# Expert x tiles transposed by 32x32 blocks on VectorE instead of TensorE, with matching quarter loads and reordered gate/up weights

A Trainium2 kernel in raw Bass, reviewed for correctness before it was run.

## The reference

~~~python
import numpy as np
import jax
import jax.numpy as jnp
def _softmax(x, axis=-1):
    return jax.nn.softmax(x, axis=axis)
def _gelu(x):
    return jax.nn.gelu(x, approximate=True)
def _silu(x):
    return jax.nn.silu(x)
def _sigmoid(x):
    return jax.nn.sigmoid(x)
def _layernorm(x, axis=-1, eps=1e-05):
    m = jnp.mean(x, axis=axis, keepdims=True)
    v = jnp.var(x, axis=axis, keepdims=True)
    return (x - m) / jnp.sqrt(v + eps)
def _scatter_add(tgt, idx, src, axis=0):
    return tgt.at[idx].add(src)
def _segment_sum(src, seg, n):
    return jax.ops.segment_sum(src, seg, n)
kernel_name = 'mk_seq_postln_d1_jaxref_r4_554610'
def setup_inputs(seed: int=0):
    np.random.seed(seed)
    _w = jnp.asarray
    def _L0_attn_setup():
        import jax, jax.numpy as jnp
        import numpy as np
        NUM_HEADS = 16
        ROPE_BASE = 10000.0
        QK_GAIN_INIT = 12.0
        EPS = 1e-06
        ROPE_MASK = jnp.asarray(np.tile([1.0, 0.0], NUM_HEADS // 2), dtype=jnp.float32)
        def _rope_cos_sin(seqlen, head_dim, dtype):
            half = head_dim // 2
            inv_freq = ROPE_BASE ** (-jnp.arange(0, half, dtype=jnp.float32) / half)
            theta = jnp.arange(seqlen, dtype=jnp.float32)[:, None] * inv_freq[None, :]
            return (jnp.cos(theta).astype(dtype), jnp.sin(theta).astype(dtype))
        def _apply_rope(t, cos, sin):
            d2 = t.shape[-1] // 2
            t1, t2 = (t[..., :d2], t[..., d2:])
            c = cos[None, :, None, :]
            s = sin[None, :, None, :]
            return jnp.concatenate([t1 * c - t2 * s, t1 * s + t2 * c], axis=-1)
        def _unit_norm(t):
            return t * jax.lax.rsqrt(jnp.sum(t * t, axis=-1, keepdims=True) + EPS)
        key = jax.random.key(seed)
        k0, k1, k2 = jax.random.split(key, 3)
        B, S, Dm = (2, 512, 512)
        x = jax.random.normal(k0, (B, S, Dm), dtype=jnp.float32)
        w_qkv = jax.random.normal(k1, (Dm, 3 * Dm), dtype=jnp.float32) * Dm ** (-0.5)
        w_out = jax.random.normal(k2, (Dm, Dm), dtype=jnp.float32) * Dm ** (-0.5)
        q_gain = jnp.full((NUM_HEADS,), QK_GAIN_INIT, dtype=jnp.float32)
        return {'x': x, 'w_qkv': w_qkv, 'w_out': w_out, 'q_gain': q_gain}
    _L0_attn_in = _L0_attn_setup()
    def _L0_ffn_setup():
        import jax, jax.numpy as jnp
        import numpy as np
        B, S, D = (4, 128, 512)
        E, K, H = (8, 2, 352)
        HS = 2 * 352
        ALPHA = 0.001
        W_SCALE = 0.02
        def _moe_forward(hidden_states, gate_w, w_gate, w_up, w_down, sw_gate, sw_up, sw_down):
            b, s, d = hidden_states.shape
            x = hidden_states.reshape(-1, d)
            T = x.shape[0]
            logits = x @ gate_w
            scores = jax.nn.softmax(logits, axis=-1)
            topk_w, topk_idx = jax.lax.top_k(scores, K)
            mask = jax.nn.one_hot(topk_idx, E, dtype=scores.dtype).sum(axis=1)
            ce = mask.mean(axis=0)
            Pi = scores.mean(axis=0)
            aux_loss = (Pi * ce * E).sum() * ALPHA
            comb = jnp.zeros((T, E), dtype=x.dtype)
            comb = comb.at[jnp.arange(T)[:, None], topk_idx].add(topk_w)
            g = jax.nn.silu(jnp.einsum('td,edh->teh', x, w_gate)) * jnp.einsum('td,edh->teh', x, w_up)
            routed = jnp.einsum('teh,ehd,te->td', g, w_down, comb)
            shared = jax.nn.silu(x @ sw_gate) * (x @ sw_up) @ sw_down
            out = (routed + shared).reshape(b, s, d)
            return (out, aux_loss)
        key = jax.random.key(seed)
        ks = jax.random.split(key, 8)
        rn = lambda k, sh: jax.random.normal(k, sh, dtype=jnp.float32)
        return {'hidden_states': rn(ks[0], (B, S, D)), 'gate_w': rn(ks[1], (D, E)) * W_SCALE, 'w_gate': rn(ks[2], (E, D, H)) * W_SCALE, 'w_up': rn(ks[3], (E, D, H)) * W_SCALE, 'w_down': rn(ks[4], (E, H, D)) * W_SCALE, 'sw_gate': rn(ks[5], (D, HS)) * W_SCALE, 'sw_up': rn(ks[6], (D, HS)) * W_SCALE, 'sw_down': rn(ks[7], (HS, D)) * W_SCALE}
    _L0_ffn_in = _L0_ffn_setup()
    _d = {'L0_attn_x': _L0_attn_in['x'], 'L0_attn_w_qkv': _L0_attn_in['w_qkv'], 'L0_attn_w_out': _L0_attn_in['w_out'], 'L0_attn_q_gain': _L0_attn_in['q_gain'], 'L0_ffn_gate_w': _L0_ffn_in['gate_w'], 'L0_ffn_w_gate': _L0_ffn_in['w_gate'], 'L0_ffn_w_up': _L0_ffn_in['w_up'], 'L0_ffn_w_down': _L0_ffn_in['w_down'], 'L0_ffn_sw_gate': _L0_ffn_in['sw_gate'], 'L0_ffn_sw_up': _L0_ffn_in['sw_up'], 'L0_ffn_sw_down': _L0_ffn_in['sw_down']}
    _x0 = _d['L0_attn_x']
    _d['L0_attn_x'] = jax.random.normal(jax.random.fold_in(jax.random.key(seed), 1), (1, 2048, 512), dtype=_x0.dtype)
    del _x0
    return _d
def reference(L0_attn_x, L0_attn_w_qkv, L0_attn_w_out, L0_attn_q_gain, L0_ffn_gate_w, L0_ffn_w_gate, L0_ffn_w_up, L0_ffn_w_down, L0_ffn_sw_gate, L0_ffn_sw_up, L0_ffn_sw_down):
    def _L0_attn_ref(x, w_qkv, w_out, q_gain):
        import jax, jax.numpy as jnp
        import numpy as np
        NUM_HEADS = 16
        ROPE_BASE = 10000.0
        QK_GAIN_INIT = 12.0
        EPS = 1e-06
        ROPE_MASK = jnp.asarray(np.tile([1.0, 0.0], NUM_HEADS // 2), dtype=jnp.float32)
        def _rope_cos_sin(seqlen, head_dim, dtype):
            half = head_dim // 2
            inv_freq = ROPE_BASE ** (-jnp.arange(0, half, dtype=jnp.float32) / half)
            theta = jnp.arange(seqlen, dtype=jnp.float32)[:, None] * inv_freq[None, :]
            return (jnp.cos(theta).astype(dtype), jnp.sin(theta).astype(dtype))
        def _apply_rope(t, cos, sin):
            d2 = t.shape[-1] // 2
            t1, t2 = (t[..., :d2], t[..., d2:])
            c = cos[None, :, None, :]
            s = sin[None, :, None, :]
            return jnp.concatenate([t1 * c - t2 * s, t1 * s + t2 * c], axis=-1)
        def _unit_norm(t):
            return t * jax.lax.rsqrt(jnp.sum(t * t, axis=-1, keepdims=True) + EPS)
        B, S, Dm = x.shape
        H = NUM_HEADS
        D = Dm // H
        qkv = (x @ w_qkv).reshape(B, S, 3, H, D)
        q, k, v = (qkv[:, :, 0], qkv[:, :, 1], qkv[:, :, 2])
        q = _unit_norm(q)
        k = _unit_norm(k)
        cos, sin = _rope_cos_sin(S, D, x.dtype)
        m = ROPE_MASK[None, None, :, None]
        q = m * _apply_rope(q, cos, sin) + (1.0 - m) * q
        k = m * _apply_rope(k, cos, sin) + (1.0 - m) * k
        logits = jnp.einsum('bshd,bthd->bhst', q, k) * q_gain[None, :, None, None]
        causal = jnp.tril(jnp.ones((S, S), dtype=bool))
        logits = jnp.where(causal[None, None], logits, jnp.finfo(logits.dtype).min)
        attn = jax.nn.softmax(logits, axis=-1)
        y = jnp.einsum('bhst,bthd->bshd', attn, v).reshape(B, S, Dm)
        return y @ w_out
    def _L0_ffn_ref(hidden_states, gate_w, w_gate, w_up, w_down, sw_gate, sw_up, sw_down):
        import jax, jax.numpy as jnp
        import numpy as np
        B, S, D = (4, 128, 512)
        E, K, H = (8, 2, 352)
        HS = 2 * 352
        ALPHA = 0.001
        W_SCALE = 0.02
        def _moe_forward(hidden_states, gate_w, w_gate, w_up, w_down, sw_gate, sw_up, sw_down):
            b, s, d = hidden_states.shape
            x = hidden_states.reshape(-1, d)
            T = x.shape[0]
            logits = x @ gate_w
            scores = jax.nn.softmax(logits, axis=-1)
            topk_w, topk_idx = jax.lax.top_k(scores, K)
            mask = jax.nn.one_hot(topk_idx, E, dtype=scores.dtype).sum(axis=1)
            ce = mask.mean(axis=0)
            Pi = scores.mean(axis=0)
            aux_loss = (Pi * ce * E).sum() * ALPHA
            comb = jnp.zeros((T, E), dtype=x.dtype)
            comb = comb.at[jnp.arange(T)[:, None], topk_idx].add(topk_w)
            g = jax.nn.silu(jnp.einsum('td,edh->teh', x, w_gate)) * jnp.einsum('td,edh->teh', x, w_up)
            routed = jnp.einsum('teh,ehd,te->td', g, w_down, comb)
            shared = jax.nn.silu(x @ sw_gate) * (x @ sw_up) @ sw_down
            out = (routed + shared).reshape(b, s, d)
            return (out, aux_loss)
        out, _aux = _moe_forward(hidden_states, gate_w, w_gate, w_up, w_down, sw_gate, sw_up, sw_down)
        return out
    x = L0_attn_x
    x = _layernorm(x + _L0_attn_ref(x, L0_attn_w_qkv, L0_attn_w_out, L0_attn_q_gain), axis=-1)
    x = _layernorm(x + _L0_ffn_ref(x, L0_ffn_gate_w, L0_ffn_w_gate, L0_ffn_w_up, L0_ffn_w_down, L0_ffn_sw_gate, L0_ffn_sw_up, L0_ffn_sw_down), axis=-1)
    return x
_drawn_inputs = setup_inputs
def setup_inputs(seed=0):
    import zlib
    import numpy as np
    out = dict(_drawn_inputs(seed))
    spreads = {'L0_attn_q_gain': (12.0, 0.2)}
    factors = {'L0_ffn_gate_w': 5.569,
     'L0_ffn_w_gate': 4.955,
     'L0_ffn_w_up': 4.85,
     'L0_ffn_w_down': 4.837,
     'L0_ffn_sw_gate': 3.861,
     'L0_ffn_sw_up': 3.774,
     'L0_ffn_sw_down': 3.781}
    for name, (base, spread) in spreads.items():
        noise = np.random.default_rng([zlib.crc32(name.encode()), seed]).standard_normal(out[name].shape)
        drawn = base * np.exp(spread * noise) if base else spread * noise
        out[name] = jnp.asarray(drawn.astype(out[name].dtype))
    for name, factor in factors.items():
        out[name] = (out[name] * factor).astype(out[name].dtype)
    return out
~~~

## The kernel before

This version passed the check below.

Parts that the change does not touch are left out, as marked.

~~~python
from contextlib import ExitStack
import numpy as np
import concourse.bass as bass
import concourse.mybir as mybir
F32 = mybir.dt.float32
F32R = mybir.dt.float32r
BF16 = mybir.dt.bfloat16
I32 = mybir.dt.int32
U32 = mybir.dt.uint32
ALU = mybir.AluOpType
ACT = mybir.ActivationFunctionType
AX = mybir.AxisListType.X
P = 128
T, D = 2048, 512
NT, KC = T // P, D // P
HEADS, HD = 16, 32
HG = 4
NG = HEADS // HG
CH = 512
NC, TPC = T // CH, CH // P
E, TOPK, FH, FS = 8, 2, 352, 704
MAX_TILES = TOPK * T // P + E - 1
UNIT_EPS, LN_EPS = 1e-6, 1e-5
RSQRT_GUESS = float(0x5F3759DF)
EXP_SAFE = 80.0
MASKED = -1.0e30
STEP_AT = [0, 4, 12, 24, 40]
SUMS_INSIDE = 11
SLOTS = STEP_AT[-1]
PROJECT_AT = {(0, 0): -15, (0, 1): -14, (0, 2): -13, (0, 3): -12, (1, 0): -9, (1, 1): -7, (1, 2): -4, (1, 3): -3,
              (2, 0): 1, (2, 1): 2, (2, 2): 3, (2, 3): 5, (3, 0): 8, (3, 1): 9, (3, 2): 10, (3, 3): 11}
NORMALISE_AT = {(0, 0): -12, (1, 0): -4, (2, 0): 4, (3, 0): 11}
ROTATE_AT = {(0, 0): -11, (1, 0): -3, (2, 0): 6, (3, 0): 13}
TURN_AT = {(0, 0): -8, (0, 1): -5, (1, 0): 1, (1, 1): 3, (2, 0): 8, (2, 1): 13, (3, 0): 16, (3, 1): 23}
STACK_AT = {(0, 0): -4, (0, 1): -2, (1, 0): 2, (1, 1): 4, (2, 0): 10, (2, 1): 15, (3, 0): 16, (3, 1): 31}
PROJECT_FIRST = {(3, 0): 8, (3, 1): 9, (3, 2): 10, (3, 3): 11}
NORMALISE_FIRST = {(2, 0): 2, (3, 0): 11}
ROTATE_FIRST = {(2, 0): 6, (3, 0): 14}
TURN_FIRST = {(1, 1): 0, (2, 0): 8, (2, 1): 13, (3, 0): 16, (3, 1): 24}
STACK_FIRST = {(1, 0): 2, (1, 1): 4, (2, 0): 10, (2, 1): 14, (3, 0): 16, (3, 1): 28}
LOAD_W_AT = 18
SPLIT_W_AT = 23
SPLIT_WO_AT = [25, 26, 28, 33, 39]
ORDER = [[0, 2, 3, 1],
# ... lines 45 to 47 left out
DIRECT = {0, 1, 2, 3, 4, 12, 16, 23, 24, 33, 37, 38, 39}
DIRECT_LAST = {0, 1, 2, 3, 5, 12, 13, 22, 24, 31, 32, 33, 38}
ADDING = [i for i in range(NC) if any(n not in DIRECT for n in range(STEP_AT[i], STEP_AT[i + 1]))]
MASK_BY_PRODUCT = {7, 20, 21, 22, 38, 39}
EARLY = 3 * TPC
LATE_X_AT = {1: [12], 2: [13], 3: [14], 5: [15]}
X_UNITS = [[0], [1], [2], [3]] + [[t, t + 1] for t in range(TPC, NT, 2)]
OPENING = [("p", n) for n in range(9)] + [("t", 0), ("p", 9), ("t", 1), ("p", 10), ("p", 11), ("t", 2)]
OPENING_HIGH = [("x", 0), ("x", 1), ("x", 2), ("p", 0), ("x", 3), ("p", 1), ("x", 4), ("x", 5), ("p", 2), ("x", 6), ("x", 7),
                ("p", 3), ("p", 4), ("x", 8), ("p", 5), ("x", 9), ("p", 6), ("x", 10), ("p", 7), ("x", 11),
                ("t", 0), ("t", 1), ("p", 8), ("p", 9), ("p", 10), ("p", 11), ("t", 2)]
OPENING_LOW = [("x", 0), ("w", 0), ("x", 1), ("x", 2), ("x", 3), ("x", 4), ("x", 5), ("x", 6), ("x", 7), ("shift", 0), ("norm", 0),
               ("x", 8), ("rotate", 0), ("x", 9), ("x", 10), ("t", 0), ("x", 11), ("t", 1), ("norm", 1), ("rotate", 1), ("t", 2)]
FILL_AT = [3, 5, 6, 9, 10, 14, 20, 21, 22, 23, 25, 28, 30]
# ... lines 62 to 79 left out
PROJECT, NORMALISE, ROTATE = (PROJECT_AT, PROJECT_FIRST), (NORMALISE_AT, NORMALISE_FIRST), (ROTATE_AT, ROTATE_FIRST)
TURN, STACK = (TURN_AT, TURN_FIRST), (STACK_AT, STACK_FIRST)
# ... lines 82 to 88 left out
def build(nc, x, x_across, w_qkv, w_out, q_gain, gate_w, w_gate, w_up, w_down, sw_gate, sw_up, sw_down,
          rope_cos, rope_sin, numbers, out):
    with ExitStack() as ctx:
        def sem(name):
            return ctx.enter_context(nc.semaphore(name))
        BASE = -(-nc.sbuf_base // 32) * 32
        TOP = 229344
# ... lines 96 to 135 left out
        scores = ctx.enter_context(nc.psum_tensor("scores", [P, 2, 2, CH], F32))
        bank = [ctx.enter_context(nc.psum_tensor(f"bank{n}", [P, CH], F32)) for n in range(4)]
        y_ps, sums_ps, qkv_ps, turn_ps = bank
        y_dram = nc.dram_tensor("y_scratch", [NG, P, T], F32, kind="Internal").ap()
        turn_dram = nc.dram_tensor("turn_scratch", [NC, 2, 2, P, CH], F32, kind="Internal").ap()
# ... lines 141 to 175 left out
        GATE, UP, DOWN = 0, 2 * KC * FH, 4 * KC * FH
        SLOT = 4 * KC * FH + 6 * D
        FIRST_H, SECOND_H = 2 * P + P // 2, 3 * P
        MIXED = P // 2
# ... lines 180 to 242 left out
        HC = [(0, P), (P, P), (2 * P, FH - 2 * P)]
        xs_dram = nc.dram_tensor("x_sorted", [MAX_TILES * P, D], F32, kind="Internal").ap()
        ys_dram = nc.dram_tensor("y_sorted", [MAX_TILES * P, D], F32, kind="Internal").ap()
        half_dram = nc.dram_tensor("first_half", [T, D], F32, kind="Internal").ap()
# ... lines 247 to 262 left out
        UNDERWAY = 3
# ... lines 264 to 289 left out
        LOTS = E + 2
        PIECES = 3
        RAW_AT = [0, KC * FH, 2 * KC * FH]
# ... lines 293 to 348 left out
        def load_piece(sp, lot, piece):
# ... lines 350 to 357 left out
            if piece < 2:
                sp.dma_start(to[:, 0:KC * n].rearrange("p (k n) -> p k n", k=KC), src.rearrange("(k p) n -> p k n", p=P)).then_inc(ffn_loaded[piece], 16)
            else:
                sp.dma_start(to[:, 0:2 * D].rearrange("p (k n) -> p k n", k=2), src[0:2 * P].rearrange("(k p) n -> p k n", p=P)).then_inc(ffn_loaded[piece], 16)
                p0 = MIXED if lot == 0 else 0
                sp.dma_start(to[p0:p0 + src.shape[0] - 2 * P, 2 * D:3 * D], src[2 * P:]).then_inc(ffn_loaded[piece], 16)
        def tail_sync(sp):
            for n in range(2):
# ... lines 366 to 388 left out
            for t in range(TPC, 2 * TPC):
                store_half(t)
            sp.wait_ge(router_steps, R_STEPS)
            load_piece(sp, 1, 2)
            wait_scattered(sp, SCATTER_ORDER[-1])
            for piece in range(PIECES):
                load_piece(sp, 2, piece)
            for n in range(2):
                sp.wait_ge(half_stored[n], 16 * STASHED // 2)
            sp.wait_ge(xs_first_loaded[1], 16)
            for c in range(STASHED // TPC):
                wait_scattered(sp, c)
                for t in range(TPC * c, TPC * (c + 1)):
                    sp.dma_start(x1[:, t], half_dram[t * P:(t + 1) * P, :]).then_inc(half_loaded, 16)
            for lot in range(3, LOTS):
                for piece in range(PIECES):
                    load_piece(sp, lot, piece)
            for t in list(range(NT - TPC)) + [NT - 2, NT - TPC, NT - 1]:
                if t <= NT - TPC:
# ... lines 408 to 412 left out
        def tail_tensor(pe):
# ... lines 414 to 433 left out
            pe_shared(pe, 0)
            pe.wait_ge(product_done, 3 * NC)
            pe.sem_inc(tile_done, 1)
            each_tile(pe, pe_tile)
            pe_shared(pe, 1)
        def each_tile(engine, step):
            for j in range(3):
                step(engine, j, (j + 1) // 2, j % 2)
            pairs = (MAX_TILES - 7) // 2
            with engine.Fori(0, pairs) as pair:
                for odd in range(2):
                    step(engine, 2 * pair + (3 + odd), pair + 2, 1 - odd)
            for j in range(3 + 2 * pairs, MAX_TILES + 1):
                step(engine, j, (j + 1) // 2, j % 2)
        def is_tile(j):
            return not isinstance(j, int) or j < MAX_TILES
        def has_last(j):
            return not isinstance(j, int) or j > 0
        def has_next(j):
            return not isinstance(j, int) or j + 1 < MAX_TILES
        def pe_tile(pe, j, half, odd):
            if isinstance(j, int) and j == 0:
                slot = slot_of(1)
                pe.wait_ge(ffn_low, PIECES)
                pe.wait_ge(xt_high, 1)
                pe.wait_ge(xt_low, 1)
                turn_x_tile(pe, 1, half, 1)
                tile_product(gate_tile, slot, GATE, j).then_inc(tile_gated, 1)
            elif is_tile(j):
                if isinstance(j, int) and j == 1:
                    pe.wait_ge(router_steps, R_STEPS)
                needs = pe.value_load(tile_needs[0:1, bass.ds(j, 1)], min_val=1, max_val=PIECES * LOTS)
                slot = pe.value_load(tile_slot[0:1, bass.ds(j, 1)], min_val=0, max_val=1)
                pe.wait_ge(ffn_low, needs)
                pe.wait_ge(xt_high, j + 1)
                pe.wait_ge(xt_low, j + 1)
                if has_last(j):
                    pe.wait_ge(tile_silu, j)
                    pe.wait_ge(tile_hidden, j)
                tile_product(gate_tile, slot, GATE, j).then_inc(tile_gated, 1)
            if has_last(j):
                pe.wait_ge(tile_hidden, j)
                if not isinstance(j, int) or j > 1:
                    pe.wait_ge(ht_low, j - 1)
                for k, (k0, kn) in enumerate(HC):
                    mm = nc.tensor.transpose(ht_ps[0:kn, k * P:(k + 1) * P], hidden[:, k0:k0 + kn], ident[:])
                mm.then_inc(hid_turned, 1)
            first = isinstance(j, int) and j == 0
            if is_tile(j):
                tile_product(up_tile, slot, UP, j).then_inc(tile_upped, 1)
            if has_next(j) and not first:
                turn_x_tile(pe, j + 1, half, 1 - odd)
            if has_last(j) and is_tile(j):
                pe_tile_down(pe, j)
        def pe_tile_down(pe, j):
            if isinstance(j, int) and j == 1:
                slot_before = slot_of(1)
                pe.wait_ge(down_read, NT)
            else:
                slot_before = pe.value_load(tile_slot[0:1, bass.ds(j - 1, 1)], min_val=0, max_val=1)
            pe.wait_ge(ht_high, j)
            pe.wait_ge(ht_low, j)
            if not isinstance(j, int) or j > 1:
                pe.wait_ge(tile_copied, j - 1)
            for m, (hs, low) in enumerate(((ht_h, 0), (ht_l, 0), (ht_h, 1))):
# ... lines 499 to 501 left out
            mm.then_inc(tile_done, 1)
        def xt_of(i):
            return (xt_second_h, xt_second_l) if isinstance(i, int) and i == 1 else (xt_h, xt_l)
        def tile_product(to, slot, first, j):
            high, low_part = xt_of(j)
            for m, (xs, low) in enumerate(((high, 0), (low_part, 0), (high, 1))):
                for k in range(KC):
                    mm = nc.tensor.matmul(to[:, 0:FH], xs[:, k, :], moving(slot, first + (low * KC + k) * FH, FH),
                                          start=(m == 0 and k == 0), stop=(m == 2 and k == KC - 1))
            return mm
        def turn_x_tile(pe, i, half, odd):
            second = isinstance(i, int) and i == 1
            if isinstance(i, int) and i < 2:
                pe.wait_ge(xs_first_loaded[i], 16)
            else:
                pe.wait_ge(xs_loaded[odd], 16 * half)
            if not isinstance(i, int) or i:
                pe.wait_ge(xt_low, i)
            else:
                pe.wait_ge(product_done, 3 * NC)
            for k in range(KC):
                mm = nc.tensor.transpose(xt_ps[:, k * P:(k + 1) * P], (x_second if second else x_tile[odd])[:, k * P:(k + 1) * P], ident[:])
            mm.then_inc(xs_turned, 1)
        def pe_turn_x1(pe, s):
            pe.wait_ge(x1_ready, s + 1)
            if s >= 2:
                pe.wait_ge(x1T_low, s - 1)
            for k in range(KC):
                mm = nc.tensor.transpose(x1T_ps[s % 2][:, k * P:(k + 1) * P], x1[:, s, k * P:(k + 1) * P], ident[:])
            mm.then_inc(x1_turned, 1)
        def pe_parts(pe, c):
            pe.wait_ge(x1T_high, TPC * (c + 1))
# ... lines 534 to 541 left out
        def pe_logits(pe, c):
            pe.wait_ge(part_copied, c + 1)
            for tt in range(TPC):
                t = TPC * c + tt
                mm = nc.tensor.transpose(logits_ps[:, 2 * E * t:2 * E * (t + 1)], part[:, c % 2, tt * P:(tt + 1) * P], ident[0:2 * E, 0:2 * E])
            mm.then_inc(logits_done, 1)
        def act_copy_parts(act, c):
            act.wait_ge(part_done, c + 1)
            if c >= 2:
                act.wait_ge(logits_done, c - 1)
            nc.scalar.copy(part[:, c % 2], part_ps[0:2 * E, :]).then_inc(part_copied, 1)
        def moving(slot, first, n, rows_=P):
            return ffn_w[0:rows_, bass.ds(slot, 1), first:first + n].rearrange("p a n -> p (a n)")
        def pe_shared(pe, half):
# ... lines 556 to 559 left out
            for c in range(NC + 1):
                for hc, (p0, p1) in enumerate(shared_chunks(half)):
                    b = half * NC + c
                    if c < NC:
                        n = b * 3 + hc
                        if n >= 2:
                            pe.wait_ge(product_done, n - 1)
                        for which in range(1 if p0 else 2):
                            if half == 1 and c == 0 and hc == 0:
# ... lines 569 to 592 left out
                            if half == 0 and NC * (c - 1) + tt == TOTALS_AFTER:
                                pe_totals(pe)
                            if half == 0 and NC * (c - 1) + tt == COUNT_AFTER:
                                pe_count(pe)
                    if hc == 0 and c == NC:
                        for tt in range(2):
                            pe_shared_down(pe, half, slot, c - 1, tt, range(2))
                        for tt in range(2):
                            pe_shared_down(pe, half, slot, c - 1, tt, range(2, 3))
                        if half == 0:
                            turn_x_tile(pe, 0, 0, 0)
                        for tt in range(2, TPC):
                            pe_shared_down(pe, half, slot, c - 1, tt, range(3))
        def pe_shared_down(pe, half, slot, c, tt, parts):
            b = half * NC + c
            n = NC * b + tt
            if parts[0] == 0 and n >= 2:
                pe.wait_ge(down_read, n - 1)
            pe.wait_ge(hid_high, 3 * b + parts[-1] + 1)
            pe.wait_ge(hid_low, 3 * b + parts[-1] + 1)
# ... lines 613 to 629 left out
        def act_split_y(act, t):
# ... lines 631 to 633 left out
            if t >= 2:
                act.wait_ge(projected, t - 1)
            nc.scalar.copy(y_h[:, t % 2], y_of(t)).then_inc(y_high, 1)
        def tail_scalar(act):
            for t in range(NT + 2):
# ... lines 639 to 643 left out
                if t in LOT0_HIGH_AT:
                    piece = LOT0_HIGH_AT.index(t)
                    act.wait_ge(ffn_loaded[piece], 16 if piece < 2 else 32)
                    if piece == 0:
                        act.wait_ge(pv_done, SLOTS * NG)
                    for src, (high, low) in areas_of(0, piece):
                        last = nc.scalar.copy(high, src)
                    last.then_inc(lot0_high, 1)
                if t >= TURN_LAG:
# ... lines 653 to 656 left out
            act_split_x(act, 0, 0)
            each_tile(act, act_tile)
            act_shared(act, 1)
            act.wait_ge(last_steps, TPC + 3)
            for i in range(TPC // 2):
                t = NT - TPC + i
                nc.scalar.activation(x1[:, t], x1[:, t], ACT.Identity, bias=last_over[:, i:i + 1], scale=last_rstd[:, i:i + 1]).then_inc(out_ready, 1)
            act.wait_ge(out_ready, NT - TPC // 2)
            act.dma_start(out_rows[(NT - TPC // 2 - 1) * P:(NT - TPC // 2) * P, :], x1[:, NT - TPC // 2 - 1]).then_inc(out_stored, 16)
        def act_split_x(act, i, odd):
            act.wait_ge(xs_turned, i + 1)
            if not isinstance(i, int) or i > 1:
                act.wait_ge(tile_upped, i)
            elif i:
                act.wait_ge(down_done, NT)
            else:
                act.wait_ge(hid_low, 3 * NC)
            nc.scalar.copy(xt_of(i)[0][:], xt_ps.rearrange("p (k n) -> p k n", k=KC)).then_inc(xt_high, 1)
            if not isinstance(i, int) or i + 2 < MAX_TILES:
                act.dma_start(x_tile[odd][:], xs_dram[bass.ds((i + 2) * P, P), :]).then_inc(xs_loaded[odd], 16)
        def act_tile(act, j, half, odd):
            if is_tile(j):
                act.wait_ge(tile_gated, j + 1)
                if has_last(j):
                    act.wait_ge(tile_hidden, j)
                nc.scalar.activation(silu_t[:], gate_tile[:, 0:FH], ACT.Silu).then_inc(tile_silu, 1)
            if has_last(j):
                act.wait_ge(hid_turned, j)
                if not isinstance(j, int) or j > 1:
                    act.wait_ge(tile_done, j)
                nc.scalar.copy(ht_h[:, 0:2], ht_ps[:, 0:2 * P].rearrange("p (k n) -> p k n", k=2))
                nc.scalar.copy(ht_h[0:FH - 2 * P, 2], ht_ps[0:FH - 2 * P, 2 * P:3 * P]).then_inc(ht_high, 1)
            if has_next(j):
                act_split_x(act, j + 1, 1 - odd)
            if has_last(j):
                act.wait_ge(tile_done, j + 1)
                if not isinstance(j, int) or j > 2:
                    act.wait_ge(ys_stored[1 - odd], 16 * half - 16)
                nc.scalar.copy(y_tile[:, 1 - odd], out_tile[:]).then_inc(tile_copied, 1)
                act.wait_ge(tile_copied, j)
                act.dma_start(ys_dram[bass.ds((j - 1) * P, P), :], y_tile[:, 1 - odd]).then_inc(ys_stored[1 - odd], 16)
        def act_norm(act, c, src, done, tiles=range(TPC)):
            act.wait_ge(ln_ready, c + 1 if done is x1_ready else NC + c + 1)
# ... lines 700 to 705 left out
        def act_shared(act, half):
            for c in range(NC):
                b = half * NC + c
                for hc, (p0, p1) in enumerate(shared_chunks(half)):
# ... lines 710 to 718 left out
                    if half == 0 and n == 2:
                        act_copy_parts(act, 3)
                    act.wait_ge(product_done, n + 1)
                    if b:
                        act.wait_ge(down_done, 4 * b)
                    nc.scalar.copy(hid_h[p0:p1, hc], silu[p0:p1, n % 2]).then_inc(hid_high, 1)
                    if half == 0 and n == 0:
                        act_norm(act, NC - 1, lambda i: x_of(TPC * (NC - 1) + i), x1_ready)
# ... lines 727 to 749 left out
        LN_STEPS = 4 + 4 + 1 + 11
        THIRD = LN_STEPS * (2 * NC - 2) + 4 + 4 + 1
        CHOSEN_STEPS = 12
        TOTAL_STEPS = 13
        TOTALS = 2 * P
        TURN_LAG = 6
        NORM_LAG = 5
        PARTS_AT = [TURN_LAG + TPC, TURN_LAG + 2 * TPC]
        STASHED = 2 * TPC
        SCATTER_ORDER = (2, 3, 0, 1)
        def wait_scattered(engine, c):
            sent = TOPK * TPC * (SCATTER_ORDER.index(c) + 1)
            for n in range(UNDERWAY):
                engine.wait_ge(scattered[n], 16 * ((sent - n + UNDERWAY - 1) // UNDERWAY))
        EXTRAS_AT = [(), (0,), (1, 2), (3,), (4, 5, 6), (7,), (10,), (11,), (12,), (14,), (), (15,)]
        EXTRAS_AFTER = [(), (8, 9), (13,), ()]
        STATS_AT = [3, 6, 9]
        NORM_AT = [5, 8]
        THIRD_AT = 10
        APPLY_AT = [5, 9, 11]
        LOT0_HIGH_AT = [8, 10, 12]
        LOT0_LOW_AT = [9, 10, 13]
        def tail_vector(dve):
# ... lines 773 to 797 left out
            dve.wait_ge(last_powered, 1)
            nc.vector.scalar_tensor_tensor(last_over[:, first], moments[:, first, 0], -1.0, last_rstd[:, first], ALU.mult, ALU.mult).then_inc(last_steps, 1)
            for i in range(TPC // 2, TPC):
                t = NT - TPC + i
# ... lines 802 to 822 left out
            dve.wait_ge(last_steps, done_ + len(tiles))
            part = slice(tiles[0], tiles[-1] + 1)
            nc.vector.tensor_scalar(last_var[:, part], moments[:, part, 1], LN_EPS, None, ALU.add).then_inc(last_steps, 1)
        def pool_last(pool, n):
            part = slice(0, TPC - 1) if n == 0 else slice(TPC - 1, TPC)
            pool.wait_ge(half_made, 1)
            pool.wait_ge(last_steps, (TPC, TPC + 2)[n])
            nc.gpsimd.tensor_tensor(last_rstd[:, part], last_var[:, part], minus_half[:].broadcast_to([P, TPC - 1 if n == 0 else 1]),
                                    ALU.pow).then_inc(last_powered, 1)
        def dve_split_x(dve, i):
            dve.wait_ge(xt_high, i + 1)
            high, low = xt_of(i)
            nc.vector.tensor_tensor(low[:], xt_ps.rearrange("p (k n) -> p k n", k=KC), high[:].bitcast(F32),
                                    ALU.subtract).then_inc(xt_low, 1)
        def dve_tile(dve, j, half, odd):
            if has_last(j):
                dve.wait_ge(ht_high, j)
                nc.vector.tensor_tensor(ht_l[:, 0:2], ht_ps[:, 0:2 * P].rearrange("p (k n) -> p k n", k=2),
                                        ht_h[:, 0:2].bitcast(F32), ALU.subtract)
                nc.vector.tensor_tensor(ht_l[0:FH - 2 * P, 2], ht_ps[0:FH - 2 * P, 2 * P:3 * P],
                                        ht_h[0:FH - 2 * P, 2].bitcast(F32), ALU.subtract).then_inc(ht_low, 1)
            first = isinstance(j, int) and j == 0
            if first:
                dve_split_x(dve, 1)
            if is_tile(j):
                dve.wait_ge(tile_silu, j + 1)
                dve.wait_ge(tile_upped, j + 1)
                if has_last(j):
                    dve.wait_ge(hid_turned, j)
                nc.vector.tensor_tensor(hidden[:], silu_t[:], up_tile[:, 0:FH], ALU.mult).then_inc(tile_hidden, 1)
            if has_next(j) and not first:
                dve_split_x(dve, j + 1)
        def final_norm(dve, c):
# ... lines 856 to 863 left out
        def dve_shared(dve, half):
            for c in range(NC):
                b = half * NC + c
                for hc, (p0, p1) in enumerate(shared_chunks(half)):
                    n = b * 3 + hc
                    dve.wait_ge(gated, 2 * n + 2)
                    dve.wait_ge(silu_done, n + 1)
                    nc.vector.tensor_tensor(silu[p0:p1, n % 2], silu[p0:p1, n % 2], scores[p0:p1, 0 if p0 else 1, n % 2, :], ALU.mult).then_inc(product_done, 1)
                    if n == 6 * NC - 1:
                        add_extras(dve, NT - 1, range(1))
                    dve.wait_ge(product_done, n + 1)
                    dve.wait_ge(hid_high, n + 1)
                    nc.vector.tensor_tensor(hid_l[p0:p1, hc], silu[p0:p1, n % 2], hid_h[p0:p1, hc].bitcast(F32), ALU.subtract).then_inc(hid_low, 1)
# ... lines 877 to 895 left out
                            add_extras(dve, NT - 1, range(1, TOPK))
                for tt in range(TPC):
                    n = 4 * b + tt
                    t = n % NT
                    if n == COPY_AFTER + 1:
                        dve.wait_ge(totalled, 1)
                        done(nc.vector.tensor_copy(totals_b[:], counts_ps[:, TOTALS:TOTALS + P]))
                        assert step[0] == TOTAL_STEPS
                    if half == 0 and c == NC - 1 and tt == 2:
                        dve_split_x(dve, 0)
                    dve.wait_ge(down_done, n + 1)
                    if half == 0 and t < STASHED:
                        if n >= 2:
                            dve.wait_ge(half_stored[n % 2], 16 * (n // 2))
                        nc.vector.tensor_tensor(stage[:, n % 2], bank[n % 2][:], x1[:, t], ALU.add).then_inc(down_read, 1)
                    else:
                        if half == 0 and tt == 0:
                            wait_scattered(dve, c)
                        if half == 1 and t == 0:
# ... lines 915 to 944 left out
        ROUTER_AT = [2, 2, 3]
        WEIGHTS_AFTER = [TPC, TPC + 1, TPC + 2, TPC + 3]
        TOTALS_AFTER, COPY_AFTER, COUNT_AFTER = 1, 2, 3
        PLACE_STEPS = 24
        R_STEPS = 40
# ... lines 950 to 1033 left out
        def pool_split_wo(pool, piece):
# ... lines 1035 to 1041 left out
            else:
                raw_part, high, low = gw_raw[:], gw_split[:, :, 0:E], gw_split[:, :, E:2 * E]
                one = ones[:, 0:1].unsqueeze(2).broadcast_to([P, KC, E])
            nc.gpsimd.tensor_tensor(high, raw_part, one, ALU.mult).then_inc(wo_high, 1)
            pool.wait_ge(wo_high, piece + 1)
            nc.gpsimd.tensor_tensor(low, raw_part, high.bitcast(F32), ALU.subtract).then_inc(wo_low, 1)
        def tail_gpsimd(pool):
            for t in range(NT):
# ... lines 1050 to 1064 left out
            for c in SCATTER_ORDER:
                for t in range(TPC * c, TPC * (c + 1)):
                    for k in range(TOPK):
                        if sent >= UNDERWAY:
                            pool.wait_ge(scattered[sent % UNDERWAY], 16 * (sent // UNDERWAY))
                        sent += 1
                        nc.gpsimd.indirect_dma_start(out=xs_dram, out_offset=bass.IndirectOffsetOnAxis(ap=place_int[:, k, t:t + 1], axis=0),
                                                     in_=x1[:, t], in_offset=None).then_inc(scattered[(sent - 1) % UNDERWAY], 16)
            wait_scattered(pool, SCATTER_ORDER[-1])
            pool.wait_ge(half_stored[0], 16 * STASHED // 2)
            pool.dma_start(x_tile[0][:], xs_dram[0:P, :]).then_inc(xs_first_loaded[0], 16)
            pool.wait_ge(half_stored[1], 16 * STASHED // 2)
            pool.dma_start(x_second[:], xs_dram[P:2 * P, :]).then_inc(xs_first_loaded[1], 16)
            pool.wait_ge(hid_low, 3 * NC)
            split_piece(pool, 1, 2)
            pool.wait_ge(router_steps, R_STEPS)
            pool.wait_ge(down_done, NT)
            for lot in range(2, LOTS):
                if lot >= 3:
                    pool.wait_ge(tile_done, pool.value_load(start_int[0:1, lot - 2:lot - 1], min_val=1, max_val=MAX_TILES + 1))
                for piece in range(PIECES):
                    split_piece(pool, lot, piece)
# ... lines 1087 to 1089 left out
            for t in range(NT):
                if t >= 4:
                    pool.wait_ge(extras_added, TOPK * (t - 3))
                if t and t % 2 == 0:
                    for landed in (t - 2, t - 1):
                        pool.wait_ge(gathered[landed % 4], 32 * (landed // 4 + 1))
                for k in range(TOPK):
                    nc.gpsimd.indirect_dma_start(out=extra[:, t % 4, k], out_offset=None, in_=ys_dram,
                                                 in_offset=bass.IndirectOffsetOnAxis(ap=place_int[:, k, t:t + 1], axis=0)).then_inc(gathered[t % 4], 16)
            pool_third(pool)
            for n in range(2):
# ... lines 1101 to 1107 left out
        def has_following(g):
            return not isinstance(g, int) or g + 1 < NG
        def each_group(engine, group):
            for g in range(NG):
                group(g)
# ... lines 1113 to 1126 left out
        def _(sp):
# ... lines 1128 to 1131 left out
            for to, of in ((cos, rope_cos), (sin, rope_sin)):
                sp.dma_start(to[:].rearrange("p c t f -> p (c t f)"), of).then_inc(tables_loaded, 16)
            sp.dma_start(gain[:], q_gain.rearrange("(a h) -> a h", a=1).broadcast_to([P, HEADS])).then_inc(tables_loaded, 16)
            for n in range(6, len(X_UNITS)):
# ... lines 1136 to 1149 left out
            def stack(g, c, which):
                C = NC * g + c
# ... lines 1152 to 1161 left out
                for s, part in enumerate(parts):
                    sp.dma_start(to[s * HD:(s + 1) * HD].bitcast(F32),
                                 turn_dram[c, which, part].rearrange("(h d) n -> d h n", d=HD)).then_inc(stacked, 16)
            def store_y(g, i):
                step = NC * g + i
                sp.wait_ge(y_ready, step + 1)
                sp.dma_start(y_dram[g, :, i * CH:(i + 1) * CH], y_norm[:, i % 2, :]).then_inc(y_stored[i % 2], 16)
            def group(g):
                for slot in range(SLOTS):
# ... lines 1171 to 1179 left out
                    if slot == LOAD_W_AT:
# ... lines 1181 to 1183 left out
                        else:
# ... lines 1185 to 1187 left out
                            sp.dma_start(wo_raw[:], w_out.rearrange("(g p) n -> p g n", p=P)).then_inc(wo_loaded, 16)
                            sp.dma_start(gw_raw[:], gate_w.rearrange("(k p) n -> p k n", p=P)).then_inc(wo_loaded, 16)
                            sp.wait_ge(y_stored[0], 16 * (NC * g + 2) // 2)
                            for t in range(TPC):
# ... lines 1192 to 1227 left out
        def pe_turn(g, c, which):
            C = NC * g + c
# ... lines 1230 to 1266 left out
        def selects(g, slot):
            return (TPC * NC - len(MASK_BY_PRODUCT)) * g + sum(is_selected(n) for n in range(slot + 1))
        def wait_exponents(engine, g, slot):
            if is_selected(slot):
                engine.wait_ge(masked, selects(g, slot))
            else:
                engine.wait_ge(exp_done, 2 * (SLOTS * g + slot) + 2)
        def pool_mask(g, slot):
            i, j = step_of(slot)
# ... lines 1276 to 1330 left out
        def act_x_high(t):
            nc.scalar.wait_ge(x_loaded[next(n for n, unit in enumerate(X_UNITS) if t in unit)], 16)
            nc.scalar.copy(xT_h[:, :, t * P:(t + 1) * P], xT_raw[:, :, t * P:(t + 1) * P]).then_inc(xT_high, 1)
        def act_copy_qkv(g, c, tt):
            C = NC * g + c
# ... lines 1336 to 1347 left out
            if later(g):
                nc.scalar.wait_ge(pv_done, SLOTS * (g - 1) + slot_of_key(3, TPC * c + tt) + 1)
            nc.scalar.copy(v_sb[:, TPC * c + tt, :], qkv_bank(n)[:, 2 * P:3 * P]).then_inc(qkv_copied, 1)
        def act_turn_high(g, c, which):
            C = NC * g + c
            nc.scalar.wait_ge(turned, 2 * C + which + 1)
            if later(g) or c:
                nc.scalar.wait_ge(turn_stored[which], 32 * C)
            nc.scalar.copy(turned_h[:, which], turn_ps[:]).then_inc(turn_high, 1)
        def act_copy_y(g, i):
            step = NC * g + i
# ... lines 1359 to 1361 left out
            elif i == 0:
                nc.scalar.wait_ge(norm_steps, 13 + 1)
            nc.scalar.copy(y_norm[:, i % 2, :], y_ps[:]).then_inc(y_copied, 1)
        def act_exp(g, slot):
            i, j = step_of(slot)
# ... lines 1367 to 1381 left out
        def _(act):
# ... lines 1383 to 1389 left out
            def group(g):
                if not later(g):
                    nc.scalar.wait_ge(shift_steps, 5)
                else:
                    act.wait_ge(exp_done, 2 * SLOTS * g)
                nc.scalar.copy(shift_now[:], shift[:, bass.ds(2 * g, 2)]).then_inc(shift_copied, 1)
                act.wait_ge(shift_copied, g + 1)
                for slot in range(SLOTS):
# ... lines 1398 to 1441 left out
        def dve_norms(g, c, inside=None):
            C = NC * g + c
# ... lines 1444 to 1454 left out
        def dve_rotate(g, c):
            C = NC * g + c
            nc.vector.wait_ge(inv_normed, C + 1)
            rows = qk[c % 2][:].rearrange("p w t h d -> p (w t h) d")
            nc.vector.tensor_tensor(rows, rows, inv_norm[:].rearrange("p w t h -> p (w t h)").unsqueeze(2)
                                    .broadcast_to([P, 2 * TPC * HG, HD]), ALU.mult).then_inc(normed, 1)
            rotate(nc.vector, 0, C, c, q_products, q_roped)
        def rotate(engine, which, C, c, products, done):
            half, shape = HD // 2, [P, TPC, HG // 2, HD // 2]
            even, prod = qk[c % 2][:, which, :, 0::2, :], rope_prod[:, which]
            first, second = even[:, :, :, 0:half], even[:, :, :, half:HD]
            cs, sn = [table[:, c].unsqueeze(2).broadcast_to(shape) for table in (cos, sin)]
            engine.wait_ge(normed, C + 1)
            engine.tensor_tensor(prod[:, 0], second, sn, ALU.mult)
            engine.tensor_tensor(prod[:, 1], first, sn, ALU.mult)
            engine.tensor_tensor(first, first, cs, ALU.mult)
            engine.tensor_tensor(second, second, cs, ALU.mult).then_inc(products, 1)
            engine.wait_ge(products, C + 1)
            engine.tensor_tensor(first, first, prod[:, 0], ALU.subtract).then_inc(done, 1)
            engine.tensor_tensor(second, second, prod[:, 1], ALU.add).then_inc(done, 1)
        def dve_turn_low(g, c, which):
            n = 2 * (NC * g + c) + which
# ... lines 1477 to 1592 left out
def kernel(L0_attn_x, L0_attn_w_qkv, L0_attn_w_out, L0_attn_q_gain, L0_ffn_gate_w, L0_ffn_w_gate, L0_ffn_w_up,
           L0_ffn_w_down, L0_ffn_sw_gate, L0_ffn_sw_up, L0_ffn_sw_down):
    import concourse.bacc as bacc
    from concourse.bass_utils import run_bass_kernel_spmd
    half = HD // 2
    inv_freq = np.float32(10000.0) ** (-np.arange(half, dtype=np.float32) / np.float32(half))
    theta = np.arange(T, dtype=np.float32)[:, None] * inv_freq.astype(np.float32)[None, :]
    x_across = L0_attn_x.reshape(T, KC, P).transpose(2, 1, 0)
    w_grouped = L0_attn_w_qkv.reshape(KC, P, 3, NG, P).transpose(3, 1, 0, 2, 4).reshape(NG, P, KC, 3 * P)
    def by_row(table):
        return table.reshape(NT, P, half).transpose(1, 0, 2).reshape(P, NT * half)
    arrays = dict(x=L0_attn_x, x_across=x_across, w_qkv=w_grouped, w_out=L0_attn_w_out, q_gain=L0_attn_q_gain,
                  gate_w=L0_ffn_gate_w, w_gate=L0_ffn_w_gate, w_up=L0_ffn_w_up, w_down=L0_ffn_w_down,
                  sw_gate=L0_ffn_sw_gate, sw_up=L0_ffn_sw_up, sw_down=L0_ffn_sw_down,
                  rope_cos=by_row(np.cos(theta)), rope_sin=by_row(np.sin(theta)), numbers=np.arange(MAX_TILES, dtype=np.float32))
    arrays = {name: np.ascontiguousarray(a) for name, a in arrays.items()}
    nc = bacc.Bacc("TRN2", target_bir_lowering=False, num_devices=1)
    args = [nc.dram_tensor(name, a.shape, mybir.dt.from_np(a.dtype), kind="ExternalInput").ap()
            for name, a in arrays.items()]
    out = nc.dram_tensor("out", L0_attn_x.shape, F32, kind="ExternalOutput").ap()
    build(nc, *args, out)
    result = run_bass_kernel_spmd(nc, [arrays], core_ids=[0])
    return result.results[0]["out"]
~~~

## The change

The change takes the four 128x128 transposes of each sorted x tile off TensorE. Each tile is loaded by four DMAs that put feature quarter q on partitions 32q to 32q+31. One VectorE block transpose then writes `xt_ps`, and the ScalarE and VectorE high/low split reorders the blocks into `xt_h` and `xt_l`. The host permutes the rows of `w_gate` and `w_up` (`by_quarter`) so that the contraction still pairs the right features.

~~~diff
--- before.py
+++ after.py
@@ -394,9 +394,9 @@
             for piece in range(PIECES):
                 load_piece(sp, 2, piece)
             for n in range(2):
                 sp.wait_ge(half_stored[n], 16 * STASHED // 2)
-            sp.wait_ge(xs_first_loaded[1], 16)
+            sp.wait_ge(xs_first_loaded[1], 16 * KC)
             for c in range(STASHED // TPC):
                 wait_scattered(sp, c)
                 for t in range(TPC * c, TPC * (c + 1)):
                     sp.dma_start(x1[:, t], half_dram[t * P:(t + 1) * P, :]).then_inc(half_loaded, 16)
@@ -456,9 +456,8 @@
                 slot = slot_of(1)
                 pe.wait_ge(ffn_low, PIECES)
                 pe.wait_ge(xt_high, 1)
                 pe.wait_ge(xt_low, 1)
-                turn_x_tile(pe, 1, half, 1)
                 tile_product(gate_tile, slot, GATE, j).then_inc(tile_gated, 1)
             elif is_tile(j):
                 if isinstance(j, int) and j == 1:
                     pe.wait_ge(router_steps, R_STEPS)
@@ -477,13 +476,10 @@
                     pe.wait_ge(ht_low, j - 1)
                 for k, (k0, kn) in enumerate(HC):
                     mm = nc.tensor.transpose(ht_ps[0:kn, k * P:(k + 1) * P], hidden[:, k0:k0 + kn], ident[:])
                 mm.then_inc(hid_turned, 1)
-            first = isinstance(j, int) and j == 0
             if is_tile(j):
                 tile_product(up_tile, slot, UP, j).then_inc(tile_upped, 1)
-            if has_next(j) and not first:
-                turn_x_tile(pe, j + 1, half, 1 - odd)
             if has_last(j) and is_tile(j):
                 pe_tile_down(pe, j)
         def pe_tile_down(pe, j):
             if isinstance(j, int) and j == 1:
@@ -508,21 +504,8 @@
                 for k in range(KC):
                     mm = nc.tensor.matmul(to[:, 0:FH], xs[:, k, :], moving(slot, first + (low * KC + k) * FH, FH),
                                           start=(m == 0 and k == 0), stop=(m == 2 and k == KC - 1))
             return mm
-        def turn_x_tile(pe, i, half, odd):
-            second = isinstance(i, int) and i == 1
-            if isinstance(i, int) and i < 2:
-                pe.wait_ge(xs_first_loaded[i], 16)
-            else:
-                pe.wait_ge(xs_loaded[odd], 16 * half)
-            if not isinstance(i, int) or i:
-                pe.wait_ge(xt_low, i)
-            else:
-                pe.wait_ge(product_done, 3 * NC)
-            for k in range(KC):
-                mm = nc.tensor.transpose(xt_ps[:, k * P:(k + 1) * P], (x_second if second else x_tile[odd])[:, k * P:(k + 1) * P], ident[:])
-            mm.then_inc(xs_turned, 1)
         def pe_turn_x1(pe, s):
             pe.wait_ge(x1_ready, s + 1)
             if s >= 2:
                 pe.wait_ge(x1T_low, s - 1)
@@ -598,10 +581,8 @@
                         for tt in range(2):
                             pe_shared_down(pe, half, slot, c - 1, tt, range(2))
                         for tt in range(2):
                             pe_shared_down(pe, half, slot, c - 1, tt, range(2, 3))
-                        if half == 0:
-                            turn_x_tile(pe, 0, 0, 0)
                         for tt in range(2, TPC):
                             pe_shared_down(pe, half, slot, c - 1, tt, range(3))
         def pe_shared_down(pe, half, slot, c, tt, parts):
             b = half * NC + c
@@ -662,19 +643,23 @@
                 t = NT - TPC + i
                 nc.scalar.activation(x1[:, t], x1[:, t], ACT.Identity, bias=last_over[:, i:i + 1], scale=last_rstd[:, i:i + 1]).then_inc(out_ready, 1)
             act.wait_ge(out_ready, NT - TPC // 2)
             act.dma_start(out_rows[(NT - TPC // 2 - 1) * P:(NT - TPC // 2) * P, :], x1[:, NT - TPC // 2 - 1]).then_inc(out_stored, 16)
+        def load_x_tile(engine, to, first_row, landed):
+            for q in range(KC):
+                engine.dma_start(to[HD * q:HD * (q + 1)].rearrange("b (r n) -> b r n", r=KC),
+                                 xs_dram[bass.ds(first_row, P), P * q:P * (q + 1)].rearrange("(r b) n -> b r n", b=HD)).then_inc(landed, 16)
         def act_split_x(act, i, odd):
             act.wait_ge(xs_turned, i + 1)
             if not isinstance(i, int) or i > 1:
                 act.wait_ge(tile_upped, i)
             elif i:
                 act.wait_ge(down_done, NT)
             else:
                 act.wait_ge(hid_low, 3 * NC)
-            nc.scalar.copy(xt_of(i)[0][:], xt_ps.rearrange("p (k n) -> p k n", k=KC)).then_inc(xt_high, 1)
+            nc.scalar.copy(by_token(xt_of(i)[0][:]), by_block(xt_ps)).then_inc(xt_high, 1)
             if not isinstance(i, int) or i + 2 < MAX_TILES:
-                act.dma_start(x_tile[odd][:], xs_dram[bass.ds((i + 2) * P, P), :]).then_inc(xs_loaded[odd], 16)
+                load_x_tile(act, x_tile[odd], (i + 2) * P, xs_loaded[odd])
         def act_tile(act, j, half, odd):
             if is_tile(j):
                 act.wait_ge(tile_gated, j + 1)
                 if has_last(j):
@@ -828,12 +813,27 @@
             pool.wait_ge(half_made, 1)
             pool.wait_ge(last_steps, (TPC, TPC + 2)[n])
             nc.gpsimd.tensor_tensor(last_rstd[:, part], last_var[:, part], minus_half[:].broadcast_to([P, TPC - 1 if n == 0 else 1]),
                                     ALU.pow).then_inc(last_powered, 1)
+        def by_block(tile):
+            return tile.rearrange("p (r k b) -> p r k b", r=KC, k=KC)
+        def by_token(tile):
+            return tile.rearrange("p k (r b) -> p r k b", r=KC)
+        def dve_turn_x(dve, i, half, odd):
+            second = isinstance(i, int) and i == 1
+            if isinstance(i, int) and i < 2:
+                dve.wait_ge(xs_first_loaded[i], 16 * KC)
+            else:
+                dve.wait_ge(xs_loaded[odd], 16 * KC * half)
+            if not isinstance(i, int) or i:
+                dve.wait_ge(xt_low, i)
+            else:
+                dve.wait_ge(product_done, 3 * NC)
+            nc.vector.transpose(xt_ps, (x_second if second else x_tile[odd])[:]).then_inc(xs_turned, 1)
         def dve_split_x(dve, i):
             dve.wait_ge(xt_high, i + 1)
             high, low = xt_of(i)
-            nc.vector.tensor_tensor(low[:], xt_ps.rearrange("p (k n) -> p k n", k=KC), high[:].bitcast(F32),
+            nc.vector.tensor_tensor(by_token(low[:]), by_block(xt_ps), by_token(high[:].bitcast(F32)),
                                     ALU.subtract).then_inc(xt_low, 1)
         def dve_tile(dve, j, half, odd):
             if has_last(j):
                 dve.wait_ge(ht_high, j)
@@ -841,8 +841,10 @@
                                         ht_h[:, 0:2].bitcast(F32), ALU.subtract)
                 nc.vector.tensor_tensor(ht_l[0:FH - 2 * P, 2], ht_ps[0:FH - 2 * P, 2 * P:3 * P],
                                         ht_h[0:FH - 2 * P, 2].bitcast(F32), ALU.subtract).then_inc(ht_low, 1)
             first = isinstance(j, int) and j == 0
+            if has_next(j):
+                dve_turn_x(dve, j + 1, half, 1 - odd)
             if first:
                 dve_split_x(dve, 1)
             if is_tile(j):
                 dve.wait_ge(tile_silu, j + 1)
@@ -901,8 +903,10 @@
                         dve.wait_ge(totalled, 1)
                         done(nc.vector.tensor_copy(totals_b[:], counts_ps[:, TOTALS:TOTALS + P]))
                         assert step[0] == TOTAL_STEPS
                     if half == 0 and c == NC - 1 and tt == 2:
+                        dve_turn_x(dve, 0, 0, 0)
+                    if half == 0 and c == NC - 1 and tt == 3:
                         dve_split_x(dve, 0)
                     dve.wait_ge(down_done, n + 1)
                     if half == 0 and t < STASHED:
                         if n >= 2:
@@ -1071,11 +1075,11 @@
                         nc.gpsimd.indirect_dma_start(out=xs_dram, out_offset=bass.IndirectOffsetOnAxis(ap=place_int[:, k, t:t + 1], axis=0),
                                                      in_=x1[:, t], in_offset=None).then_inc(scattered[(sent - 1) % UNDERWAY], 16)
             wait_scattered(pool, SCATTER_ORDER[-1])
             pool.wait_ge(half_stored[0], 16 * STASHED // 2)
-            pool.dma_start(x_tile[0][:], xs_dram[0:P, :]).then_inc(xs_first_loaded[0], 16)
+            load_x_tile(pool, x_tile[0], 0, xs_first_loaded[0])
             pool.wait_ge(half_stored[1], 16 * STASHED // 2)
-            pool.dma_start(x_second[:], xs_dram[P:2 * P, :]).then_inc(xs_first_loaded[1], 16)
+            load_x_tile(pool, x_second, P, xs_first_loaded[1])
             pool.wait_ge(hid_low, 3 * NC)
             split_piece(pool, 1, 2)
             pool.wait_ge(router_steps, R_STEPS)
             pool.wait_ge(down_done, NT)
@@ -1598,12 +1602,14 @@
     inv_freq = np.float32(10000.0) ** (-np.arange(half, dtype=np.float32) / np.float32(half))
     theta = np.arange(T, dtype=np.float32)[:, None] * inv_freq.astype(np.float32)[None, :]
     x_across = L0_attn_x.reshape(T, KC, P).transpose(2, 1, 0)
     w_grouped = L0_attn_w_qkv.reshape(KC, P, 3, NG, P).transpose(3, 1, 0, 2, 4).reshape(NG, P, KC, 3 * P)
+    def by_quarter(w):
+        return w.reshape(E, KC, KC, HD, FH).transpose(0, 2, 1, 3, 4).reshape(E, D, FH)
     def by_row(table):
         return table.reshape(NT, P, half).transpose(1, 0, 2).reshape(P, NT * half)
     arrays = dict(x=L0_attn_x, x_across=x_across, w_qkv=w_grouped, w_out=L0_attn_w_out, q_gain=L0_attn_q_gain,
-                  gate_w=L0_ffn_gate_w, w_gate=L0_ffn_w_gate, w_up=L0_ffn_w_up, w_down=L0_ffn_w_down,
+                  gate_w=L0_ffn_gate_w, w_gate=by_quarter(L0_ffn_w_gate), w_up=by_quarter(L0_ffn_w_up), w_down=L0_ffn_w_down,
                   sw_gate=L0_ffn_sw_gate, sw_up=L0_ffn_sw_up, sw_down=L0_ffn_sw_down,
                   rope_cos=by_row(np.cos(theta)), rope_sin=by_row(np.sin(theta)), numbers=np.arange(MAX_TILES, dtype=np.float32))
     arrays = {name: np.ascontiguousarray(a) for name, a in arrays.items()}
     nc = bacc.Bacc("TRN2", target_bir_lowering=False, num_devices=1)
~~~

## The check

The check is the build for the chip, then a run in the instruction-level simulator with its race detector on. The run must end, and the outputs must be finite and agree with the reference within bounds. The ways it can end:

A. it passes
B. a data race: two accesses to the same memory (SBUF, PSUM or DRAM) that nothing orders, a PSUM bank conflict among them
C. a semaphore race: a wait that different increments can meet, or an increment or clear that is not ordered with a wait and can change what the wait sees
D. deadlock or hang: instructions wait on each other for ever, whether the build finds the cycle, the simulator stops, or the run times out
E. NaN or inf turns up in an output or on the way
F. wrong values: finite, but they differ from the reference by more than the check allows
G. a read of memory that was never written or still holds another tile's data, or an access out of bounds
H. the build refuses the kernel: no space, an operand or instruction that the hardware rules do not allow, or a check of the builder such as low-precision accumulation
I. the chip stops the program with an error

## The review, before the run

**Layout.**
- `load_x_tile` gives `x_tile[32q+b, 128r+n] = xs[32r+b, 128q+n]`.
- The Trainium skill (VectorE, "The three transpose paths") describes the DVE transpose as independent 32x32 blocks. With n = 32k+i this gives `xt_ps[32q+i, 128r+32k+b] = xs[32r+b, 128q+32k+i]`.
- `by_block` names these columns (r k b). `by_token` sends them to `xt[p, k, 32r+b]`, so the token index is right and chunk k, partition 32q+i holds feature 128q+32k+i.
- `by_quarter` moves feature 128q+32k+i to row 128k+32q+i, which `"(k p) n -> p k n"` reads into the same place. Router and shared weights work from `x1T`, so leaving them unpermuted is right.

**Semaphore counts.**
- Each load is now 4 × 16 = 64. `xs_first_loaded[i]` is awaited at `16 * KC` by DVE and by SP.
- `xs_loaded[odd]` is awaited at 64·half. At j=1, tile 2 needs 64 on [0]. At j=2, tile 3 needs 64 on [1]. At j=3, half 2 asks for 128 on [0], tiles 2 and 4. At j=37, half 19 matches tiles 2, 4, …, 38, which are 19 loads.
- The loop passes `pair + 2`, which agrees with `(j + 1) // 2`.
- The next load into a slot follows `xs_turned`, which follows the full wait on the previous load. No partial count from a later load can satisfy an earlier wait.

**`x_tile`.** DVE reads it, and ACT refills it after `act.wait_ge(xs_turned, i + 1)`. The increment is now on the DVE transpose itself. Safe.

**`xt_ps`.**
- The DVE write of tile i waits `xt_low >= i`, and that split itself waited for ACT's read through `xt_high`.
- Tile 0 waits `product_done` 12, so the shared products have been read, and Silu's reads precede those.
- PE no longer touches the bank during the tiles. Before `pe_shared(pe, 1)`, PE has waited `xt_low` 39, so both readers are finished. Four chunks of 128 fp32 fill the bank, so no neighbour shares it.

**`xt_h`, `xt_l`.** ACT still waits `tile_upped >= i`, or `down_done` NT for tile 1, or `hid_low` for tile 0. DVE follows through `xt_high`. These waits are explicit and did not depend on PE having done the transpose.

**Deadlock.**
- At c=3, tt=2, DVE waits for the first load. The old DVE wait on `xt_high` at that point already needed it, through PE. PE now goes on with its down products, and DVE takes the split at tt=3 after ACT's copy.
- In `dve_tile(j)` the turn sits after `ht_low` and before the hidden product. ACT at j gives `ht_high`, then waits `xs_turned` j+2 and `tile_upped` j+1. DVE needs only `ht_high` j, the load and its own earlier `xt_low` to turn. PE's up product does not wait for the new turn. No cycle.
- At j=0, the turn of tile 1 needs only Pool's second load and `xt_low` 1. `dve_split_x(dve, 1)` then waits for ACT, as before.

**Tail.** `has_next` ends at j=37 with tile 38, whose load ACT issues at i=36. No turn lacks a load.

**Operands.**
- The split uses three free dimensions, as `rotate` already does with its broadcast tables. Shapes are [128, 4, 4, 32] throughout.
- The transpose writes fp32 to PSUM. The Trainium skill (PSUM page) allows VectorE 4-byte writes there.
- `xt_ps` was already used without `[:]`, which suggests an access pattern.
- DMA destinations start at partitions 0, 32, 64 and 96, step partitions only in dim 0, and read 512-byte runs.

**Numerics.** An fp32 transpose moves values, and only the order of features in the contraction changes. Padding rows stay in their own token columns.

**Least trusted place:** `nc.vector.transpose(xt_ps, ...)`, a whole [128, 512] fp32 operand going to PSUM. The skill's table lists this path as going to SBUF, so a builder restriction, or a block order other than in place, would break it. Hidden lines that use `xs_loaded` or alias `xt_ps` are a smaller doubt.

Chances: A 0.82, B 0.03, C 0.01, D 0.03, E 0.01, F 0.03, G 0.01, H 0.05, I 0.01.

Forecast: A

## The result

The version passed the check. It also gave the right result on a Trainium2 chip.

## Which parts matter

Each of these was run through the same check:

- the change without its part at lines 481 to 524 (from `first = isinstance(j, int) and j == 0`) of the kernel before: failed with a semaphore race ("SemaphoreRace: PE (I-5089) waits for semaphore $207 xs_loaded0 >= 16, which can be met by Activation (I-8875) (incremented it to 16) and also by Activation (I-8878) (incremented it to 64): on hardware the wait may pass after either.")

## Why

**Load counts.** Each tile load is now four DMAs on one semaphore, and each adds 16. Every wait printed above on those semaphores grew with it. DVE waits `xs_first_loaded[i], 16 * KC` or `xs_loaded[odd], 16 * KC * half`, and SP waits `xs_first_loaded[1], 16 * KC`. Only the sum of all four reaches 64.

The next load into a slot is issued after `act.wait_ge(xs_turned, i + 1)`. That increment follows DVE's full wait on the previous load, so increments of two loads do not mix. The last even tile checks out: at j=37, `half` is 19, and tiles 2 to 38 make 19 loads.

The run with a part left out bears on this point. With lines 481 to 524 kept, PE still turns tiles from 2 on and waits `16 * half`. It stopped on "PE (I-5089) waits for semaphore $207 xs_loaded0 >= 16". The tool says the wait can be met by the increment to 16 and also by the one to 64.

Value 16 on that semaphore needs `half` 1 and slot 0. That is j=1, turning tile 2. One of the four quarters would have satisfied it. Leaving SP's wait at 16 would be the same slip (not run).

**The bank `xt_ps`.** The writer is now DVE.
- Before turning tile i > 0, DVE waits `dve.wait_ge(xt_low, i)`. Its split of tile i-1 gave that count after waiting for `xt_high` at i, so ACT's copy of tile i-1 had ended too.
- Tile 0 waits `product_done` at 12, as PE did.
- PE's last tile, j=38, waits `xt_low` at 39 before `pe_shared(pe, 1)`.

Omitting the `xt_low` wait would have left only DVE's own queue order between the split of tile 0 and the transpose of tile 1 into the bank (not run).

**`x_tile` reuse.** The transpose itself carries `.then_inc(xs_turned, 1)`, so ACT refills the slot only after DVE has read it.

**No cycle.** In `dve_tile` the turn comes after the `ht_low` step and before the hidden product. It needs `ht_high` j, the load, and DVE's own earlier split. ACT issues the load of tile j+1 inside `act_split_x` for i = j-1, which is two trips earlier (before `each_tile` for j=1; at j=0, tile 1 is loaded by Pool). PE's up product no longer has a turn behind it.

In the shared phase, DVE turns tile 0 at `tt == 2` and splits at `tt == 3`. The former split at `tt == 2` already needed the same load by way of PE and ACT.

**Layout.** The load puts `xs[32r+b, 128q+n]` at partition 32q+b, column 128r+n. Transposing each 32x32 block in place leaves token 32r+b of feature 128q+32k+i at partition 32q+i, block (r, k).

`by_block` and `by_token` then give chunk k with tokens in order, and `by_quarter` puts that feature's weight at row 128k+32q+i. Dropping `by_quarter` for either weight would pair wrong features and give finite wrong values (not run).

**What is not settled.** Only one part was left out, and that run mixes PE turns with the new loads. It shows the wait counts matter, and nothing about the layout, the bank ordering or the `tt` placement. Those rest on the code and the full pass. Where `xt_ps` lies among the banks is in omitted lines. Whether the kernel became faster is not shown.

## On a chip

This version also gave the right result on a Trainium2 chip, so the fp32 VectorE transpose into PSUM, which the skill's transpose table lists only as going to SBUF, is confirmed there for this kernel. How often the chip run was repeated, and with which timings, is not shown. The orderings therefore rest on the semaphores in the code and on the race detector.

## The review in hindsight

The forecast was right. The deciding step was working the counts with numbers: "Each load is now 4 × 16 = 64", then following `half` to j=37 and noting that the next load follows the full wait. The run with a part left out failed on exactly that kind of count, so the effort went to the right place.

The layout derivation, from load through block transpose to `by_quarter`, worked out the indices without any run, provided each block is transposed in place, which the review named among its doubts.

The place given least trust, `nc.vector.transpose(xt_ps, ...)` into PSUM, turned out legal in the build and correct on the chip. Doubting it was fair, since the skill's table names SBUF as that path's destination.

One small gap is in the deadlock part. It says DVE needs "the load" to turn tile j+1 but does not place that load in ACT's order. `act_split_x` issues it for i = j-1, two trips earlier, which completes the argument.

## What to carry to other kernels

When one DMA becomes several on the same semaphore, scale every wait on it, on every engine. Then check that the next batch is issued only after a wait for the full sum; the run above with an old wait of 16 left in place failed as a semaphore race.

VectorE transposes independent 32x32 blocks. Replacing a full TensorE transpose therefore means following one element's indices through the load, the block transpose, the reordering copy and the weight rows.

When a PSUM buffer's writer moves to another engine, list its readers again and find the wait that holds the new writer behind each.
